# A change to a kernel

A Trainium2 kernel in raw Bass. Each change is traced through the code before it is run; then its result is given, and at the end why.

## The inputs

From the reference program:

~~~python
kernel_name = 'mk_decoder_preln_d2_seqx_r8_9b6d20'
~~~

The reference program's inputs, by name, type and shape:

~~~text
x: float32 [16, 128, 128]
ctx_1024: float32 [16, 77, 128]
mask_SxS2_bk1: bool [128, 77]
L0_attn_Wq: float32 [128, 128]
L0_attn_Wk: float32 [128, 128]
L0_attn_Wv: float32 [128, 128]
L0_attn_Wo: float32 [128, 128]
L0_xattn_W_q: float32 [128, 1024]
L0_xattn_W_k: float32 [128, 1024]
L0_xattn_W_v: float32 [128, 1024]
L0_xattn_W_o: float32 [1024, 128]
L0_ffn_weight: float32 [128, 128]
L0_ffn_bias: float32 [128]
L1_attn_Wg: float32 [128, 128]
L1_attn_bg: float32 [128]
L1_attn_Wv: float32 [128, 128]
L1_attn_bv: float32 [128]
L1_attn_Wd: float32 [128, 128]
L1_attn_bd: float32 [128]
L1_xattn_Wq: float32 [128, 128]
L1_xattn_bq: float32 [128]
L1_xattn_Wk: float32 [128, 128]
L1_xattn_bk: float32 [128]
L1_xattn_Wv: float32 [128, 128]
L1_xattn_bv: float32 [128]
L1_xattn_Wo: float32 [128, 128]
L1_xattn_bo: float32 [128]
L1_ffn_norm_gamma: float32 [128]
L1_ffn_slot_norm_gamma: float32 [128]
L1_ffn_slot_embeds: float32 [8, 64, 128]
L1_ffn_w1: float32 [8, 128, 512]
L1_ffn_b1: float32 [8, 512]
L1_ffn_w2: float32 [8, 512, 128]
L1_ffn_b2: float32 [8, 128]
~~~

## The kernel

This version passes the check below. Parts that the changes do not touch are left out, as marked.

~~~python
from collections import namedtuple
from contextlib import ExitStack
import numpy as np
import concourse.bass as bass
from concourse import mybir
F32, BF16, F16, I32, U8 = (mybir.dt.float32, mybir.dt.bfloat16, mybir.dt.float16, mybir.dt.int32, mybir.dt.uint8)
FP8 = mybir.dt.float8e4
ALU = mybir.AluOpType
ACT = mybir.ActivationFunctionType
AX = mybir.AxisListType
B, S, D = 16, 128, 128
H, DK = 16, 8
HD = 64
C2 = 77
NG, HG = 4, 4
NCH = H * HD // 128
E, SL, HID = 8, 64, 512
NHC = HID // 128
HEADS = (6, 5, 5)
FIRST = (0, 6, 11)
COLS = H * C2
PC = 10
# ... lines 23 to 28 left out
AHEAD = 12
BG, BV, BD, BQ, GAMMA, SGAMMA, BVX, B1 = range(8)
N_ROWS = B1
def wait(eng, sem, value):
    if isinstance(value, int) and value <= 0:
        return
    eng.wait_ge(sem, value)
def inside(k, n):
    return not isinstance(k, int) or 0 <= k < n
def valid(b):
    return inside(b, B)
# ... lines 40 to 48 left out
def Sems(nc, ctx, prefix, names):
    return namedtuple("Sems", names)(*[ctx.enter_context(nc.semaphore(f"{prefix}_{n}")) for n in names.split()])
# ... lines 51 to 64 left out
SCALE_STEPS, RMS_STEPS = 4, 8
def scale_step(dve, m, first, last, step, rms=False):
# ... lines 67 to 70 left out
    var, veps, rstd, tmp, ssq = m.mv[:, cut, 1], m.veps[:, cut], m.rstd[:, cut], m.tmp16[:, cut], m.ssq[:, cut]
# ... lines 72 to 88 left out
def row_scale(dve, m, first, last, rms=False):
    for step in range(RMS_STEPS):
        scale_step(dve, m, first, last, step, rms)
STATS_OF = ("first", "self", "wide", "lin", "scan", "cross")
def row_stats(dve, m, b):
    dve.bn_stats(m.bn[:, b, :], m.x[:, b, :]).then_inc(m.s_stats, 1)
def stats_done(dve, m, stage, n):
    dve.wait_ge(m.s_stats, B * STATS_OF.index(stage) + n)
def normalise(dve, m, out, b, **how):
    return dve.tensor_scalar(out, m.x[:, b, :], m.mv[:, b, 0:1], m.rstd[:, bass.ds(b, 1)], ALU.subtract, ALU.mult, **how)
# ... lines 99 to 104 left out
def load_block(nc, ctx, m, d):
    s = Sems(nc, ctx, "ld", "ident self_w rot ones")
    rows = (d.L1_attn_bg, d.L1_attn_bv, d.L1_attn_bd, d.L1_xattn_bq, d.L1_ffn_norm_gamma, d.L1_ffn_slot_norm_gamma,
# ... lines 108 to 110 left out
        def _(sp):
            for g in range(4):
                sp.dma_start(m.x[:, 4 * g:4 * g + 4, :], d.x[4 * g:4 * g + 4].rearrange("b t f -> t b f")).then_inc(m.s_x[g], 16)
            sp.dma_start(m.headmask[:, :], d.headmask).then_inc(m.s_first, 16)
            sp.dma_start(m.quarter[:, :], d.quarter).then_inc(m.s_first, 16)
            sp.dma_start(m.wo0[:, :], d.L0_attn_Wo).then_inc(m.s_first, 16)
        @block.scalar
        def _(act):
            act.dma_start(m.ident[:, :], d.ident).then_inc(s.ident, 16)
            act.dma_start(m.wqk[:, 0, :], d.L0_attn_Wq).then_inc(s.self_w, 16)
            act.dma_start(m.wqk[:, 1, :], d.L0_attn_Wk).then_inc(s.self_w, 16)
            act.dma_start(m.wv0[:, :], d.L0_attn_Wv).then_inc(m.s_first, 16)
            act.dma_start(m.rope[:, :, :, :], d.rope).then_inc(m.s_first, 16)
            act.wait_ge(s.ones, 1)
            act.activation(m.scrap[:, :], m.ones[:, 0:1], ACT.Exp).then_inc(s.ones, 1)
        @block.gpsimd
        def _(pool):
            pool.memset(m.causal[:, :, :], 0.0).then_inc(m.s_causal, 1)
            pool.wait_ge(m.s_causal, 1)
            pool.affine_select(out=m.causal[:, :, :], in_=m.causal[:, :, :], compare_op=ALU.is_ge, fill=MASKED, base=0,
                               pattern=[[0, HG], [-1, 128]], channel_multiplier=1).then_inc(m.s_causal, 1)
# ... lines 132 to 147 left out
    def loads(sp):
# ... lines 149 to 166 left out
def keys_block(nc, ctx, m):
# ... lines 168 to 170 left out
    with ExitStack() as tmp, nc.Block() as block:
        sb = lambda n, sh, dt: tmp.enter_context(nc.sbuf_tensor(n, sh, dt))
# ... lines 173 to 187 left out
        def _(pe):
# ... lines 189 to 195 left out
            for n in range(6):
                i, half = divmod(n, 2)
# ... lines 198 to 202 left out
            for n in range(8):
                kind, half, odd = n // 4, n // 2 % 2, n % 2
                rows = slice(64 * odd, 64 * odd + 64)
# ... lines 206 to 228 left out
        def _(act):
# ... lines 230 to 234 left out
            act.activation(m.vec[:, :], pW[:, 0:NV], ACT.Copy).then_inc(s.vec_c, 1)
            for n in range(6):
                i, half = divmod(n, 2)
                act.wait_ge(s.turn, n + 1)
                act.activation(wT[:, i, 4 * half:4 * half + 4, :], ps[n % 4][:, :].rearrange("p (c n) -> p c n", c=4),
                               ACT.Copy).then_inc(s.turned, 1)
            for n in range(8):
                kind, half, odd = n // 4, n // 2 % 2, n % 2
                act.wait_ge(s.fold, n + 1)
                own = bass.ds(8 * half + odd, 4, 2)
                act.activation((m.score_w if kind == 0 else m.value_w)[:, own, :], pF[odd][:, :, :], ACT.Copy,
                               scale=float(HD) ** -0.5 if kind == 0 else 1.0).then_inc(s.folded, 1)
            for g in range(B // KB):
                act.wait_ge(s.kT, g + 1)
                act.activation(m.ck[:, 1, KB * g:KB * g + KB, :], ps[g][:, 0:KB * C2].rearrange("p (b k) -> p b k", b=KB),
                               ACT.Copy).then_inc(s.kTc, 1)
            act.wait_ge(s.wt, 1)
            act.activation(m.ffn_wT[:, :], pW[:, 0:128], ACT.Copy).then_inc(s.vec_c, 1)
            act.wait_ge(s.sn_t, 1)
            act.wait_ge(s.prep, 3)
            act.activation(m.snT[:, :], pSn[:, :], ACT.Copy, scale=m.gg[:, 0:1]).then_inc(s.vec_c, 1)
            act.wait_ge(s.bias, 1)
            act.activation(m.cross_bias[:, :], pF[0][:, 0, :], ACT.Copy).then_inc(s.biasc, 1)
# ... lines 258 to 262 left out
        def _(dve):
# ... lines 264 to 268 left out
            link(dve.tensor_scalar(w8[:, 1, :], w_clip[:, 1, :], 0.5, None, ALU.mult, saturate=False))
            link(dve.tensor_copy(w_val[:, 0, :], w8[:, 0, :]))
            link(dve.tensor_scalar(w_val[:, 1, :], w8[:, 1, :], 2.0, None, ALU.mult))
            link(dve.tensor_tensor(w_big[:, :], m.w_raw[:, :], m.w_raw[:, :], ALU.mult))
            link(dve.tensor_scalar(w_big[:, :], w_big[:, :], 128.0 ** 2, None, ALU.is_gt))
            dve.copy_predicated(w_val[:, 0, :], w_big[:, :].bitcast(I32), w_val[:, 1, :]).then_inc(s.prep, 1)
            link(dve.tensor_tensor(slots2[:, :, :], m.slots[:, :, :], m.slots[:, :, :], ALU.mult))
            link(dve.tensor_reduce(ss[:, :], slots2[:, :, :], AX.X, ALU.add))
            link(dve.tensor_scalar(ss[:, :], ss[:, :], 1e-24, None, ALU.max))
            rsqrt_seed(dve, link, rs[:, :], ss[:, :])
            for _ in range(3):
                rsqrt_newton(dve, link, rs[:, :], ss[:, :], t4[:, :])
            link(dve.tensor_scalar(rs[:, :], rs[:, :], float(D) ** 0.5, None, ALU.mult))
            dve.tensor_tensor(slots2[:, :, :], m.slots[:, :, :], rs[:, :].unsqueeze(2).broadcast_to([128, 4, 128]),
                              ALU.mult).then_inc(s.prep, 1)
            dve.wait_ge(s.vec_c, 1)
            dve.tensor_tensor(m.gg[:, :], m.vec[:, GAMMA:GAMMA + 1], m.vec[:, SGAMMA:SGAMMA + 1], ALU.mult).then_inc(s.prep, 1)
            dve.tensor_copy(bv_rows[:, :], m.vec[:, BVX:BVX + 1].broadcast_to([128, 128])).then_inc(s.bvb, 1)
            dve.tensor_scalar(m.half_b[:, 0:1], m.vec[:, BG:BG + 1], 0.5, None, ALU.mult).then_inc(s.bf, 1)
            dve.tensor_scalar(m.half_b[:, 1:2], m.vec[:, BD:BD + 1], 0.5, None, ALU.mult).then_inc(s.bf, 1)
            dve.tensor_scalar(m.half_b[:, 2:3], m.vec[:, BQ:BQ + 1], float(DK) ** -0.5, None, ALU.mult).then_inc(s.bf, 1)
# ... lines 290 to 296 stand in the diff
    PSCALE = 2048.0
    W = 3 * DK + 1
    with ExitStack() as tmp, nc.Block() as block:
        sb = lambda n, sh, dt=F32: tmp.enter_context(nc.sbuf_tensor(f"cross_{n}", sh, dt))
        pb = lambda n, sh, dt=F32: tmp.enter_context(nc.psum_tensor(f"cross_{n}", sh, dt))
        xn, xnT = sb("xn", [128, 2, 128]), sb("xnT", [128, 128])
        qk = sb("qk", [128, 2, 128])
        kmask = sb("kmask", [128, 2, H, C2])
        vx = sb("vx", [128, 3, H, W], BF16)
        vf, vr = sb("vf", [128, 2, H, DK]), sb("vr", [128, H, DK])
        prob = sb("prob", [128, NG, HG, K])
        p1, p2 = sb("p1", [128, NG, HG, 128], F16), sb("p2", [128, NG, HG, 128], F16)
        mx = sb("mx", [128, 2, HG])
        rec = sb("rec", [128, H])
        raw, att, attT = sb("raw", [128, 128]), sb("att", [128, 128]), sb("attT", [128, 128])
        pS = [pb(f"pS{i}", [128, 512]) for i in range(3)]
        pT = [pb(f"pT{i}", [128, HG, 128]) for i in range(2)]
        pX, pO, pY = pb("pX", [128, 4, 128]), pb("pO", [128, 512]), pb("pY", [128, 128])
        XT, Q, V, AT = (pX[:, i, :] for i in range(4))
        SC = lambda v: pS[v % 3][:, 0:HG * K].rearrange("p (a b) -> p a b", a=HG)
        O = pO[:, 0:H * W].rearrange("p (h w) -> p h w", h=H)
        heads = lambda x: x.rearrange("p (h w) -> p h w", h=H)
        N = B + 4
        group = lambda v: 0 <= v < NG * B
        @block.tensor
        def _(pe):
            def score(v):
                if group(v):
                    b, g = divmod(v, NG)
                    wait(pe, s.q, b + 1)
                    wait(pe, s.km, v + 1)
                    wait(pe, s.ex, v - 2)
                    pe.matmul(SC(v), qk[:, b % 2, :], kmask[:, b % 2, HG * g:HG * g + HG, :], start=True, stop=True).then_inc(s.sc, 1)
            def turn(v):
                if group(v):
                    wait(pe, s.ex, v + 1)
                    wait(pe, s.ptc, v - 1)
                    for i in range(HG):
                        ins = pe.transpose(pT[v % 2][0:K, i, :], prob[:, v % NG, i, :], m.ident[:, :])
                    ins.then_inc(s.pt, 1)
            def weigh(v):
                if group(v):
                    b, g = divmod(v, NG)
                    wait(pe, s.ptc, v + 1)
                    if g == 0:
                        wait(pe, s.vx, 4 * b + 5)
                        wait(pe, s.red, 2 * b)
# ... lines 344 to 347 left out
                    ins.then_inc(s.pv, 1)
            pe.wait_ge(s.xn, 1)
            pe.transpose(XT, xn[:, 0, :], m.ident[:, :]).then_inc(s.xt, 1)
# ... lines 351 to 384 left out
        def _(dve):
            def top(v):
                if group(v):
                    wait(dve, s.sc, v + 1)
                    wait(dve, s.ex, v - 1)
                    dve.tensor_reduce(mx[:, v % 2, :], SC(v), AX.X, ALU.max, negate=True).then_inc(s.mx, 1)
            def rest(v):
                if group(v):
                    g = v % NG
                    wait(dve, s.pt1, v + 1)
                    wait(dve, s.pv, v - 3)
                    dve.scalar_tensor_tensor(out=p2[0:K, g, :, :], in0=pT[v % 2][0:K, :, :], scalar=PSCALE,
                                             in1=p1[0:K, g, :, :], op0=ALU.mult, op1=ALU.subtract).then_inc(s.ptc, 1)
# ... lines 398 to 436 left out
        def _(pool):
            def pieces(t):
                value, out = vf[0:K, t % 2, :, :], vx[0:K, t % 3, :, :]
                wait(pool, s.vf, t + 1)
                wait(pool, s.pv, 4 * (t - 2))
                pool.tensor_copy(out[:, :, 0:DK], value).then_inc(s.vx, 1)
                wait(pool, s.vx, 4 * t + 2)
                pool.tensor_tensor(vr[0:K, :, :], value, out[:, :, 0:DK], ALU.subtract).then_inc(s.vx, 1)
                wait(pool, s.vx, 4 * t + 3)
                pool.tensor_copy(out[:, :, DK:2 * DK], vr[0:K, :, :]).then_inc(s.vx, 1)
                wait(pool, s.vx, 4 * t + 4)
                pool.tensor_tensor(out[:, :, 2 * DK:3 * DK], vr[0:K, :, :], out[:, :, DK:2 * DK], ALU.subtract).then_inc(s.vx, 1)
            pool.memset(vx[:, :, :, W - 1:W], 1.0).then_inc(s.vx, 1)
            for t in range(N):
                q = t % 2
                if valid(t - 3):
                    wait(pool, s.red, 2 * (t - 2))
                    wait(pool, s.ot, t - 3)
                    pool.tensor_tensor(heads(att[:, :]), heads(raw[:, :]), rec[:, :].unsqueeze(2).broadcast_to([128, H, DK]),
                                       ALU.mult).then_inc(s.nrm, 1)
                if valid(t):
                    for g in range(NG):
                        own = slice(HG * g, HG * g + HG)
                        wait(pool, s.sc, 4 * (t - 2) + g + 1)
                        pool.tensor_tensor(kmask[:, q, own, :], m.ck[:, 1, t, :].unsqueeze(1).broadcast_to([128, HG, C2]),
                                           m.headmask[:, own].unsqueeze(2).broadcast_to([128, HG, C2]), ALU.mult).then_inc(s.km, 1)
                    pieces(t)
                    wait(pool, s.xn, t + 1)
                    pool.tensor_tensor(m.x[:, t, :], m.x[:, t, :], m.cross_bias[:, :], ALU.add).then_inc(s.xb, 1)
        @block.scalar
        def _(act):
            def expo(v):
                if group(v):
                    wait(act, s.mx, v + 1)
                    wait(act, s.pt, v - 3)
                    for i in range(HG):
                        ins = act.activation(prob[:, v % NG, i, :], SC(v)[:, i, :], ACT.Exp, bias=mx[:, v % 2, i:i + 1])
                    ins.then_inc(s.ex, 1)
            def half(v):
                if group(v):
                    wait(act, s.pt, v + 1)
                    wait(act, s.pv, v - 3)
                    act.activation(p1[0:K, v % NG, :, :], pT[v % 2][0:K, :, :], ACT.Copy, scale=PSCALE).then_inc(s.pt1, 1)
            for t in range(N):
                v = NG * (t - 1)
                if valid(t):
                    wait(act, s.xt, t + 1)
                    wait(act, s.proj, t)
                    act.activation(xnT[:, :], XT, ACT.Copy).then_inc(s.xtc, 1)
                expo(v)
                half(v - 2)
                if valid(t):
                    wait(act, s.proj, t + 1)
                    wait(act, s.sc, 4 * (t - 1))
                    act.activation(qk[:, t % 2, :], Q, ACT.Identity, bias=m.half_b[:, 2:3],
                                   scale=float(DK) ** -0.5).then_inc(s.q, 1)
                expo(v + 1)
                half(v - 1)
                if valid(t):
                    wait(act, s.vp, t + 1)
                    wait(act, s.vx, 4 * (t - 2) + 5)
                    act.activation(vf[0:K, t % 2, :, :], heads(V[0:K, :]), ACT.Copy).then_inc(s.vf, 1)
                expo(v + 2)
                half(v)
                if valid(t - 3):
                    wait(act, s.ot, t - 2)
                    wait(act, s.y, t - 3)
# ... lines 504 to 691 stand in the diff
                if valid(t - 3):
                    wait(pool, s.red, 2 * (t - 2))
# ... lines 694 to 764 stand in the diff
def chunk_pieces(i):
    lo, hi = 128 * i, min(128 * i + 128, B * C2)
    for b in range(lo // C2, (hi - 1) // C2 + 1):
        k0, k1 = max(lo, C2 * b) - C2 * b, min(hi, C2 * b + C2) - C2 * b
        cut = k0 + (k1 - k0) // 16 * 16
        for first, end in ((k0, cut), (cut, k1)):
            if first < end:
                yield b, first, end, C2 * b + first - lo
def stores_until(i):
    return sum(len(list(chunk_pieces(k))) for k in range(i % 2, i + 1, 2))
def last_chunk(b):
    return (C2 * b + C2 - 1) // 128
def values_before(t):
    return 4 + sum(VALUES_IN[:t])
def values_in(t):
    return VALUES_IN[t] if t < len(VALUES_IN) else 0
def wide_attention(nc, ctx, m, d):
    s = Sems(nc, ctx, "wide", "xn xt xtc key_made key_kept key_kept_act value_made value_kept sc mx ex sum rec nrm pt ptc y res zero")
    stored = [ctx.enter_context(nc.semaphore(f"wide_stored{i}")) for i in range(2)]
    loaded = [ctx.enter_context(nc.semaphore(f"wide_loaded{i}")) for i in range(DEEP)]
    mixed_dram = nc.dram_tensor("wide_mixed_hbm", (B, H, C2, 128), F32).ap()
    with ExitStack() as tmp, nc.Block() as block:
        sb = lambda n, sh, dt=F32: tmp.enter_context(nc.sbuf_tensor(f"wide_{n}", sh, dt))
        pb = lambda n, sh, dt=F32: tmp.enter_context(nc.psum_tensor(f"wide_{n}", sh, dt))
        xn, xnT = sb("xn", [128, 2, 128]), sb("xnT", [128, 2, 128])
# ... lines 790 to 792 left out
        prob, probT = sb("prob", [128, 2, PC * 128]), sb("probT", [128, 2, PC, 128])
        mx, sums, rec = sb("mx", [128, 2, H]), sb("sums", [128, 2, H]), sb("rec", [128, 2, H])
        pS = [pb(f"pS{i}", [128, 512]) for i in range(3)]
        pT = [pb(f"pT{i}", [128, 4, 128]) for i in range(2)]
        pK, pV = pb("pK", [128, 512]), pb("pV", [128, 512])
        pX = pb("pX", [128, 4, 128])
        XT, Y = pX[:, 0, :], pX[:, 1, :]
        SC = lambda g: pS[g][:, 0:HEADS[g] * C2].rearrange("p (a b) -> p a b", a=HEADS[g])
        own = lambda g: slice(FIRST[g], FIRST[g] + HEADS[g])
        heads = lambda t, g: prob[:, t % 2, C2 * FIRST[g]:C2 * (FIRST[g] + HEADS[g])].rearrange("p (a b) -> p a b", a=HEADS[g])
        ctxT = m.ck[:, 0, :, :].rearrange("p b k -> p (b k)")
        N = B + 2
# ... lines 805 to 817 left out
        def fold_values(pe, n):
            i, k = divmod(n, 4)
            rows = min(128, B * C2 - 128 * i)
# ... lines 821 to 825 left out
        def keep_keys(dve, n):
            group, h = divmod(n, H)
# ... lines 828 to 835 left out
        def keep_values(act, n):
            i, k = divmod(n, 4)
            rows = min(128, B * C2 - 128 * i)
# ... lines 839 to 844 left out
        def _(sp):
            for i in range(CHUNKS):
# ... lines 847 to 850 left out
                for b in range(B):
                    if last_chunk(b) == i:
# ... lines 853 to 856 left out
                        rows = mixed_dram[b].rearrange("h k f -> (h k) f")
# ... lines 858 to 862 left out
        def _(pe):
            def scores(t, g):
                wait(pe, s.ex, 3 * (t - 1) + g + 1)
                pe.matmul(SC(g), xnT[:, t % 2, :], keys[:, t // GB % 2, t % GB, own(g), :], start=True, stop=False)
                pe.matmul(SC(g), m.ident16[:, :], m.xmask[:, 0:HEADS[g], :], start=False, stop=True).then_inc(s.sc, 1)
            def turn(b, g):
                v = 3 * b + g
                wait(pe, s.nrm, v + 1)
                wait(pe, s.ptc, v - 1)
                lo, hi = PARTS[g]
                for c in range(lo, hi):
                    ins = pe.transpose(pT[v % 2][:, c - lo, :], prob[:, b % 2, 128 * c:128 * c + 128], m.ident[:, :])
                ins.then_inc(s.pt, 1)
# ... lines 876 to 938 left out
        def _(dve):
            def top(t, g):
                wait(dve, s.sc, 3 * t + g + 1)
                wait(dve, s.ex, 3 * (t - 2) + g + 1)
                dve.tensor_reduce(mx[:, t % 2, own(g)], SC(g), AX.X, ALU.max, negate=True).then_inc(s.mx, 1)
# ... lines 944 to 987 left out
        def _(pool):
            for p in range(2):
                pool.memset(prob[:, p, COLS:PC * 128], 0.0).then_inc(s.zero, 1)
            pool.wait_ge(s.zero, 2)
            for t in range(B):
                for g in range(3):
                    wait(pool, s.rec, 3 * t + g + 1)
                    pool.tensor_tensor(heads(t, g), heads(t, g), rec[:, t % 2, own(g)].unsqueeze(2).broadcast_to([128, HEADS[g], C2]),
                                       ALU.mult).then_inc(s.nrm, 1)
        @block.scalar
        def _(act):
            def expo(t, g):
                wait(act, s.mx, 3 * t + g + 1)
                wait(act, s.pt, 3 * (t - 1))
                for j in range(HEADS[g]):
                    h = FIRST[g] + j
                    ins = act.activation(prob[:, t % 2, C2 * h:C2 * h + C2], SC(g)[:, j, :], ACT.Exp, bias=mx[:, t % 2, h:h + 1])
                ins.then_inc(s.ex, 1)
# ... lines 1006 to 1040 left out
def linear_and_scan(nc, ctx, m):
    l = Sems(nc, ctx, "lin", "x8 xb xt xtc y yc yb res")
    s = Sems(nc, ctx, "scan", "xn xt xtc pr thd th inp a h ht res")
    LG, G = 4, 2
    LS, NS = B // LG, B // G
    with ExitStack() as tmp, nc.Block() as block:
        sb = lambda n, sh, dt=F32: tmp.enter_context(nc.sbuf_tensor(f"ls_{n}", sh, dt))
        pb = lambda n, sh: tmp.enter_context(nc.psum_tensor(f"ls_{n}", sh, F32))
        x8, xb, xbT = sb("x8", [128, 2, LG, 128], FP8), sb("xb", [128, 2, LG, 128], BF16), sb("xbT", [128, 2, LG, 128], BF16)
        y16, yb = sb("y16", [128, 2, LG, 128], F16), sb("yb", [128, 2, LG, 128])
        xn, xnT = sb("xn", [128, 2, G, 128]), sb("xnT", [128, 2, G, 128])
# ... lines 1052 to 1124 left out
        def _(pool):
            for t in range(LS):
                q = t % 2
                wait(pool, l.yc, t + 1)
                wait(pool, l.res, t - 1)
                pool.tensor_tensor(yb[:, q, :, :], y16[:, q, :, :], m.ffn_bias[:, :].unsqueeze(1).broadcast_to([128, LG, 128]),
                                   ALU.add).then_inc(l.yb, 1)
            for k in range(NS):
                wait(pool, s.thd, k + 1)
                wait(pool, s.h, k - 1)
                pool.tensor_scalar(a[:, k % 2, :, :], th[:, k % 2, 2, :, :], 0.499, 0.5, ALU.mult, ALU.add).then_inc(s.a, 1)
# ... lines 1136 to 1196 left out
        sb = lambda n, sh, dt=F32: tmp.enter_context(nc.sbuf_tensor(f"rt_{n}", sh, dt))
        pb = lambda n: tmp.enter_context(nc.psum_tensor(f"rt_{n}", [128, 4, 128], F32))
        xn, xnT = sb("xn", [128, 4, 128]), sb("xnT", [128, 2, 128])
# ... lines 1200 to 1206 left out
        N = B + 3
        @block.sync
        def _(sp):
            sp.dma_start(m.b2[:, :, :], d.L1_ffn_b2.partition_broadcast(128)).then_inc(m.s_b2, 16)
            for e in range(2):
                load_expert(sp, m, d, e, e)
# ... lines 1213 to 1278 left out
        def _(pool):
            def body(t, p):
                q = p
                if valid(t):
                    wait(pool, s.rd, t + 1)
                    pool.tensor_tensor(dispT[:, q, :, :], dispT[:, q, :, :], rd[:, q, :].unsqueeze(2).broadcast_to([128, 4, 128]),
                                       ALU.mult).then_inc(s.dn, 1)
            for t in range(B):
                body(t, t % 2)
# ... lines 1288 to 1316 left out
def load_expert(sp, m, d, e, q, first=True, second=True):
# ... lines 1318 to 1321 left out
def experts(nc, ctx, m, d):
# ... lines 1323 to 1325 left out
    with ExitStack() as tmp, nc.Block() as block:
        sb = lambda n, sh, dt=F32: tmp.enter_context(nc.sbuf_tensor(f"ex_{n}", sh, dt))
# ... lines 1328 to 1341 left out
        def _(sp):
            with sp.Fori(1, E // 2) as r:
                for q in range(2):
                    e = 2 * r + q
                    sp.wait_ge(s.h, 8 * (e - 1))
                    load_expert(sp, m, d, e, q, second=False)
                    sp.wait_ge(s.eo, 2 * (e - 1))
                    load_expert(sp, m, d, e, q, first=False)
# ... lines 1350 to 1374 left out
        def _(act):
            def body(e, q, pair):
                if inside(e, E):
                    wait(act, s.eo, 2 * (e - 1))
                    wait(act, s.b1, e + 1)
                    for c in range(NHC):
                        for k in range(2):
                            n = 2 * c + k
                            wait(act, s.h, 8 * e + n + 1)
                            act.activation(hT[:, q, c, 512 * k:512 * k + 512], pH[n % 4][:, :], ACT.Gelu,
                                           bias=b1[:, q, c:c + 1]).then_inc(s.hc, 1)
            run(act, body)
        @block.vector
        def _(dve):
            dve.wait_ge(m.s_b2, 16)
            def body(e, q, pair):
# ... lines 1391 to 1394 left out
                if inside(e1, E):
                    for r in range(2):
                        wait(dve, s.eo, 2 * e1 + r + 1)
                        for i in range(2):
                            rows, own = slice(SL * i, SL * i + SL), slice(SL * q1, SL * q1 + SL)
# ... lines 1400 to 1404 left out
def combine(nc, ctx, m, out):
    s = Sems(nc, ctx, "cb", "rc y res out")
    NC = ES // 128
    with ExitStack() as tmp, nc.Block() as block:
        sb = lambda n, sh, dt=F32: tmp.enter_context(nc.sbuf_tensor(f"cb_{n}", sh, dt))
        pb = lambda n: tmp.enter_context(nc.psum_tensor(f"cb_{n}", [128, 128], F32))
        rc = sb("rc", [128, B])
        res = sb("res", [128, B, 128])
        pY = [pb(f"pY{i}") for i in range(4)]
        @block.tensor
        def _(pe):
            for b in range(B):
                wait(pe, s.res, b - 3)
                for c in range(NC):
                    ins = pe.matmul(pY[b % 4][:, :], m.combT[:, b, c, :], m.eo[:, c, b // 8, b // 2 % 4, b % 2, :],
                                    start=c == 0, stop=c == NC - 1)
                ins.then_inc(s.y, 1)
        @block.vector
        def _(dve):
            dve.reciprocal(rc[:, :], m.comb_sum[:, :]).then_inc(s.rc, 1)
            dve.wait_ge(s.rc, 1)
            for b in range(B):
                dve.wait_ge(s.y, b + 1)
                dve.scalar_tensor_tensor(out=res[:, b, :], in0=pY[b % 4][:, :], scalar=rc[:, b:b + 1], in1=m.x[:, b, :],
                                         op0=ALU.mult, op1=ALU.add).then_inc(s.res, 1)
        @block.sync
        def _(sp):
            for k in range(4):
                sp.wait_ge(s.res, 4 * k + 4)
                sp.dma_start(out[4 * k:4 * k + 4].rearrange("b t f -> t b f"), res[:, 4 * k:4 * k + 4, :]).then_inc(s.out, 16)
            sp.wait_ge(s.out, 64)
def decoder_program(nc, d, out):
    ctx = ExitStack()
    with ctx:
        m = Memory()
        sb = lambda n, sh, dt=F32: ctx.enter_context(nc.sbuf_tensor(n, sh, dt))
        sem = lambda n: ctx.enter_context(nc.semaphore(n))
# ... lines 1442 to 1444 left out
        m.ident, m.ident16, m.ones = sb("ident_s", [128, 128]), sb("ident16", [128, 128], BF16), sb("ones", [128, 4 * C2])
# ... lines 1446 to 1448 left out
        m.half_b, m.gg = sb("half_b", [128, 3]), sb("gg", [128, 1])
# ... lines 1450 to 1452 left out
        m.wq1, m.wv1, m.wo1 = sb("wq1", [128, 128]), sb("wv1", [128, 128]), sb("wo1", [128, 128])
        m.bo1 = sb("bo1", [1, 128])
        m.s_first, m.s_rest, m.s_causal, m.s_link = sem("first_weights"), sem("rest"), sem("causal"), sem("link")
        m.s_x, m.s_stats = [sem(f"x{g}") for g in range(4)], sem("stats")
        m.link_count, m.all_rest = [0], 0
        with ExitStack() as attn:
            sa = lambda n, sh, dt=F32: attn.enter_context(nc.sbuf_tensor(n, sh, dt))
            m.ck = sa("ck", [128, 2, B, C2])
            m.cross_bias = sa("cross_bias", [128, 128])
            m.headmask, m.quarter = sa("headmask_s", [128, H]), sa("quarter_s", [128, HG])
            with ExitStack() as first:
                sf = lambda n, sh, dt=F32: first.enter_context(nc.sbuf_tensor(n, sh, dt))
                m.wqk, m.rope = sf("wqk", [128, 4, 128]), sf("rope_s", [128, 2, 2, 128])
                m.wv0, m.wo0 = sf("wv0", [128, 128]), sf("wo0", [128, 128])
                m.causal, m.xmask = sf("causal", [128, HG, 128], BF16), sf("xmask", [128, max(HEADS), C2], BF16)
                m.score_w, m.value_w = sf("score_w", [128, H, 128]), sf("value_w", [128, H, 128])
                with ExitStack() as raw:
                    sr = lambda n, sh, dt=F32: raw.enter_context(nc.sbuf_tensor(n, sh, dt))
                    m.ctx_raw = sr("ctx_raw", [C2, B, D])
                    m.vec_rows = sr("vec_rows", [N_ROWS + E * NHC, 128])
                    m.w_raw, m.mask8 = sr("ffn_w_raw", [128, 128]), sr("mask8", [128, C2], U8)
                    m.wk_wide, m.wk_narrow, m.bk_row = sr("wk_wide", [128, H * HD]), sr("wk_narrow", [128, 128]), sr("bk_row", [1, 128])
                    m.wq_wide, m.wv_wide = sr("wq_wide", [128, H * HD]), sr("wv_wide", [128, H * HD])
# ... lines 1476 to 1482 stand in the diff
            cross_attention(nc, ctx, m)
        m.combT, m.comb_sum = sb("combT", [128, B, ES // 128, 128]), sb("comb_sum", [128, B])
        m.slotsT = sb("slotsT", [128, E, B, SL])
        m.w1, m.w2, m.b2 = sb("w1", [128, 2, HID]), sb("w2", [128, 2, NHC, 128]), sb("b2", [128, E, 128])
        m.s_w1, m.s_w2, m.s_b2 = [sem("w1a"), sem("w1b")], [sem("w2a"), sem("w2b")], sem("b2")
        route(nc, ctx, m, d)
        m.eo = sb("eo", [128, E // 2, 2, 4, 2, 128])
        experts(nc, ctx, m, d)
        combine(nc, ctx, m, out)
def shape_constants():
    inv = (1.0 / np.float32(10000.0) ** (np.arange(0, DK, 2, dtype=np.float32) / np.float32(DK))).astype(np.float32)
    theta = (np.arange(S, dtype=np.float32)[:, None] * inv[None, :]).astype(np.float32)
    cos = np.repeat(np.cos(theta), 2, axis=-1).T
    sin = np.repeat(np.sin(theta), 2, axis=-1).T
    scale = np.float32(1.0) / np.sqrt(np.float32(DK))
    rope = np.empty((D, 2, 2, S), np.float32)
    for i, table in enumerate((cos, sin)):
        rope[:, i, 0] = np.tile(table, (H, 1)) * scale
        rope[:, i, 1] = np.tile(table, (H, 1))
    headmask = np.arange(D)[:, None] // DK == np.arange(H)[None, :]
    quarter = np.arange(D)[:, None] // DK % HG == np.arange(HG)[None, :]
    return {"ident": np.eye(128, dtype=np.float32), "rope": rope, "headmask": headmask.astype(np.float32),
            "quarter": quarter.astype(np.float32)}
# ... lines 1506 to 1525 left out
~~~

## The check

Each version is built for the chip and then run in the instruction-level simulator with its race detector on. The run must end, and the outputs must be finite and agree with the reference within bounds. A version can fail by a data race, a semaphore race, a deadlock, NaN or inf, wrong values, a read of memory that it has not written, or a refusal by the build. The simulator fills memory that was never written with NaN and refuses most reads of bytes that still belong to an earlier tile.

## Change 1, to the kernel above

~~~diff
--- before.py
+++ after.py
@@ -290,7 +290,7 @@
             for i in range(max(HEADS)):
                 dve.tensor_scalar(m.xmask[:, i, :], m.mask8[:, :], MASKED, None, ALU.mult).then_inc(s.bf, 1)
             dve.wait_ge(s.bf, 3 + max(HEADS))
-            row_scale(dve, m, AHEAD, B)
+            row_scale(dve, m, B // 2, B)
 def cross_attention(nc, ctx, m):
     s = Sems(nc, ctx, "cross", "xn xt xtc proj q km vp vf vx sc mx ex pt pt1 ptc pv red nrm ot otc y res xb")
     K = C2
@@ -504,188 +504,156 @@
                     act.activation(attT[:, :], AT, ACT.Copy).then_inc(s.otc, 1)
                 expo(v + 3)
                 half(v + 1)
-def quarter_attention(nc, ctx, m, name, K, cross, loads=None):
-    s = Sems(nc, ctx, name, "xn xt xtc proj q km vp vf vx sc mx ex pt pt1 ptc pv red nrm ot otc y yc res "
-             + ("xb" if cross else "rope"))
-    wv, wo = (m.wv1, m.wo1) if cross else (m.wv0, m.wo0)
+def self_attention(nc, ctx, m, loads):
+    s = Sems(nc, ctx, "self", "xn xt xtc proj q km vp vf vx sc mx ex pt pt1 ptc pv red nrm ot otc y yc res rope")
     PSCALE = 2048.0
     W = 3 * DK + 1
     with ExitStack() as tmp, nc.Block() as block:
-        sb = lambda n, sh, dt=F32: tmp.enter_context(nc.sbuf_tensor(f"{name}_{n}", sh, dt))
-        pb = lambda n, sh, dt=F32: tmp.enter_context(nc.psum_tensor(f"{name}_{n}", sh, dt))
+        sb = lambda n, sh, dt=F32: tmp.enter_context(nc.sbuf_tensor(f"self_{n}", sh, dt))
+        pb = lambda n, sh, dt=F32: tmp.enter_context(nc.psum_tensor(f"self_{n}", sh, dt))
         xn, xnT = sb("xn", [128, 2, 128]), sb("xnT", [128, 2, 128])
         rot = sb("rot", [128, 2, 2, 128])
         qk = sb("qk", [128, 2, 2, 128])
-        kmask = sb("kmask", [128, 2, HG, K])
+        kmask = sb("kmask", [128, 2, HG, S])
         vx = sb("vx", [128, 3, H, W], BF16)
         vf, vr = sb("vf", [128, 2, H, DK]), sb("vr", [128, H, DK])
-        prob = sb("prob", [128, NG, HG, K])
+        prob = sb("prob", [128, NG, HG, S])
         p1, p2 = sb("p1", [128, NG, HG, 128], F16), sb("p2", [128, NG, HG, 128], F16)
-        mx = sb("mx", [128, 2, HG])
+        mx = sb("mx", [128, NG, HG])
         rec = sb("rec", [128, H])
         raw, att, attT, y = sb("raw", [128, 128]), sb("att", [128, 128]), sb("attT", [128, 128]), sb("y", [128, 2, 128])
-        pS = [pb(f"pS{i}", [128, 512]) for i in range(3)]
+        pS = [pb(f"pS{i}", [128, HG, S]) for i in range(3)]
         pT = [pb(f"pT{i}", [128, HG, 128]) for i in range(2)]
         pP, pX, pO = pb("pP", [128, 4, 128]), pb("pX", [128, 4, 128]), pb("pO", [128, 512])
         XT, V, AT, Y = (pX[:, i, :] for i in range(4))
-        SC = lambda v: pS[v % 3][:, 0:HG * K].rearrange("p (a b) -> p a b", a=HG)
+        SC = lambda v: pS[v % 3][:, :, :]
         O = pO[:, 0:H * W].rearrange("p (h w) -> p h w", h=H)
         heads = lambda x: x.rearrange("p (h w) -> p h w", h=H)
-        N = B + 4
-        group = lambda v: 0 <= v < NG * B
+        N = B + 6
         @block.tensor
         def _(pe):
             pe.wait_ge(m.s_causal, 2)
-            def score(v):
-                b, g = divmod(v, NG)
-                rows = slice(32 * g, 32 * g + 32)
+            def scores(b, k):
+                if not valid(b):
+                    return
+                first = NG * b + 2 * k
                 wait(pe, s.q, b + 1)
                 wait(pe, s.km, b + 1)
-                wait(pe, s.ex, v - 2)
-                return pe.matmul(SC(v), qk[rows, b % 2, 0, :], kmask[rows, b % 2, :, :], start=True, stop=cross)
-            def scores(v):
-                if not group(v):
-                    return
-                if cross:
-                    score(v).then_inc(s.sc, 1)
-                elif v % 2 == 0:
-                    score(v)
-                    score(v + 1)
-                    for u in (v, v + 1):
-                        pe.matmul(SC(u), m.ident16[:, :], m.causal[:, :, :], start=False, stop=True).then_inc(s.sc, 1)
-            def turn(v):
-                if group(v):
+                wait(pe, s.ex, first - 1)
+                for v in (first, first + 1):
+                    rows = slice(32 * (v % NG), 32 * (v % NG) + 32)
+                    pe.matmul(SC(v), qk[rows, b % 2, 0, :], kmask[rows, b % 2, :, :], start=True, stop=False)
+                for v in (first, first + 1):
+                    pe.matmul(SC(v), m.ident16[:, :], m.causal[:, :, :], start=False, stop=True).then_inc(s.sc, 1)
+            def turn(b, g):
+                if valid(b):
+                    v = NG * b + g
                     wait(pe, s.ex, v + 1)
                     wait(pe, s.ptc, v - 1)
                     for i in range(HG):
-                        ins = pe.transpose(pT[v % 2][0:K, i, :], prob[:, v % NG, i, :], m.ident[:, :])
+                        ins = pe.transpose(pT[v % 2][:, i, :], prob[:, g, i, :], m.ident[:, :])
                     ins.then_inc(s.pt, 1)
-            def weigh(v):
-                if group(v):
-                    b, g = divmod(v, NG)
-                    wait(pe, s.ptc, v + 1)
+            def weigh(b, g):
+                if valid(b):
+                    wait(pe, s.ptc, NG * b + g + 1)
                     if g == 0:
                         wait(pe, s.vx, 4 * b + 5)
                         wait(pe, s.red, 2 * b)
                     for i in range(HG):
                         h = HG * g + i
-                        pe.matmul(O[:, h, :], p1[0:K, g, i, :], vx[0:K, b % 3, h, :], start=True, stop=False)
-                        ins = pe.matmul(O[:, h, :], p2[0:K, g, i, :], vx[0:K, b % 3, h, :], start=False, stop=True)
+                        pe.matmul(O[:, h, :], p1[:, g, i, :], vx[:, b % 3, h, :], start=True, stop=False)
+                        ins = pe.matmul(O[:, h, :], p2[:, g, i, :], vx[:, b % 3, h, :], start=False, stop=True)
                     ins.then_inc(s.pv, 1)
-            pe.wait_ge(s.xn, 1)
-            pe.transpose(XT, xn[:, 0, :], m.ident[:, :]).then_inc(s.xt, 1)
             for t in range(N):
-                v = NG * (t - 1)
-                scores(v)
-                turn(v - 2)
-                weigh(v - 4)
+                turn(t - 3, 3)
+                scores(t - 2, 1)
+                if valid(t - 4):
+                    wait(pe, s.nrm, t - 3)
+                    wait(pe, s.vf, min(t, B))
+                    wait(pe, s.yc, t - 4)
+                    pe.transpose(AT, att[:, :], m.ident[:, :]).then_inc(s.ot, 1)
+                weigh(t - 3, 0)
+                turn(t - 2, 0)
+                weigh(t - 3, 1)
+                if valid(t - 4):
+                    wait(pe, s.otc, t - 3)
+                    pe.matmul(Y, attT[:, :], m.wo0[:, :], start=True, stop=True).then_inc(s.y, 1)
+                weigh(t - 3, 2)
+                turn(t - 2, 1)
+                weigh(t - 3, 3)
+                if valid(t):
+                    wait(pe, s.xn, t + 1)
+                    wait(pe, s.vf, t)
+                    wait(pe, s.yc, t - 3)
+                    pe.transpose(XT, xn[:, t % 2, :], m.ident[:, :]).then_inc(s.xt, 1)
+                scores(t - 1, 0)
                 if valid(t):
                     wait(pe, s.xtc, t + 1)
-                    if cross:
-                        wait(pe, s.q, t)
-                        pe.matmul(pP[:, 0, :], m.wq1[:, :], xnT[:, t % 2, :], start=True, stop=True).then_inc(s.proj, 1)
-                    else:
-                        wait(pe, s.rope, 2 * t)
-                        for i in range(4):
-                            ins = pe.matmul(pP[:, i, :], m.wqk[:, i, :], xnT[:, t % 2, :], start=True, stop=True)
-                        ins.then_inc(s.proj, 1)
-                scores(v + 1)
-                turn(v - 1)
-                weigh(v - 3)
-                if valid(t):
-                    wait(pe, s.yc, t - 3)
-                    pe.matmul(V[0:K, :], m.ck[:, 0, t, :] if cross else xnT[:, t % 2, :], wv[:, :],
-                              start=True, stop=True).then_inc(s.vp, 1)
-                scores(v + 2)
-                turn(v)
-                weigh(v - 2)
-                if valid(t - 3):
-                    wait(pe, s.nrm, t - 2)
-                    wait(pe, s.vf, min(t + 1, B))
-                    wait(pe, s.yc, t - 3)
-                    pe.transpose(AT, att[:, :], m.ident[:, :]).then_inc(s.ot, 1)
-                scores(v + 3)
-                turn(v + 1)
-                weigh(v - 1)
-                if valid(t - 3):
-                    wait(pe, s.otc, t - 2)
-                    pe.matmul(Y, attT[:, :], wo[:, :], start=True, stop=True).then_inc(s.y, 1)
-                if valid(t + 1):
-                    wait(pe, s.xn, t + 2)
-                    wait(pe, s.vf, t + 1)
-                    pe.transpose(XT, xn[:, (t + 1) % 2, :], m.ident[:, :]).then_inc(s.xt, 1)
+                    wait(pe, s.rope, 2 * t)
+                    for i in range(4):
+                        ins = pe.matmul(pP[:, i, :], m.wqk[:, i, :], xnT[:, t % 2, :], start=True, stop=True)
+                    ins.then_inc(s.proj, 1)
+                    pe.matmul(V, xnT[:, t % 2, :], m.wv0[:, :], start=True, stop=True).then_inc(s.vp, 1)
+                turn(t - 2, 2)
         @block.vector
         def _(dve):
-            def top(v):
-                if group(v):
+            def top(b, g):
+                if valid(b):
+                    v = NG * b + g
                     wait(dve, s.sc, v + 1)
-                    wait(dve, s.ex, v - 1)
-                    dve.tensor_reduce(mx[:, v % 2, :], SC(v), AX.X, ALU.max, negate=True).then_inc(s.mx, 1)
-            def rest(v):
-                if group(v):
-                    g = v % NG
+                    wait(dve, s.ex, v - 3)
+                    dve.tensor_reduce(mx[:, g, :], SC(v), AX.X, ALU.max, negate=True).then_inc(s.mx, 1)
+            def rest(b, g):
+                if valid(b):
+                    v = NG * b + g
                     wait(dve, s.pt1, v + 1)
                     wait(dve, s.pv, v - 3)
-                    dve.scalar_tensor_tensor(out=p2[0:K, g, :, :], in0=pT[v % 2][0:K, :, :], scalar=PSCALE,
-                                             in1=p1[0:K, g, :, :], op0=ALU.mult, op1=ALU.subtract).then_inc(s.ptc, 1)
-            normalise(dve, m, xn[:, 0, :], 0).then_inc(s.xn, 1)
+                    dve.scalar_tensor_tensor(out=p2[:, g, :, :], in0=pT[v % 2][:, :, :], scalar=PSCALE, in1=p1[:, g, :, :],
+                                             op0=ALU.mult, op1=ALU.subtract).then_inc(s.ptc, 1)
             for t in range(N):
-                v = NG * (t - 1)
-                if t == B:
-                    stats_done(dve, m, name, AHEAD)
+                if valid(t):
+                    wait(dve, s.xt, t - 1)
+                    normalise(dve, m, xn[:, t % 2, :], t).then_inc(s.xn, 1)
+                top(t - 2, 3)
+                rest(t - 2, 0)
+                if t == 2:
+                    for step in range(2):
+                        scale_step(dve, m, 4, B, step)
+                top(t - 1, 0)
+                rest(t - 2, 1)
+                top(t - 1, 1)
                 if valid(t - 3):
                     wait(dve, s.pv, 4 * (t - 2))
                     wait(dve, s.nrm, t - 3)
                     dve.reciprocal(rec[:, :], O[:, :, W - 1]).then_inc(s.red, 1)
                     dve.tensor_reduce(heads(raw[:, :]), O[:, :, 0:3 * DK].rearrange("p h (j w) -> p h w j", j=3), AX.X,
                                       ALU.add).then_inc(s.red, 1)
-                top(v)
-                rest(v - 3)
-                top(v + 1)
-                if valid(t) and not cross:
+                if valid(t):
                     wait(dve, s.proj, t + 1)
                     wait(dve, s.q, t)
                     dve.tensor_tensor(rot[:, 0, :, :], pP[:, 0:2, :], m.rope[:, 0, :, :], ALU.mult).then_inc(s.rope, 1)
                     dve.tensor_tensor(rot[:, 1, :, :], pP[:, 2:4, :], m.rope[:, 1, :, :], ALU.mult).then_inc(s.rope, 1)
-                if t == 0 and not cross:
+                if t == 0:
                     first_stats(dve, m, 4, B)
-                rest(v - 2)
-                if t == 1:
-                    for step in range(2):
-                        scale_step(dve, m, B // 2 if cross else 4, B, step)
-                top(v + 2)
-                if valid(t + 1):
-                    wait(dve, s.xt, t)
-                    normalise(dve, m, xn[:, (t + 1) % 2, :], t + 1).then_inc(s.xn, 1)
-                rest(v - 1)
-                top(v + 3)
-                if valid(t - 4):
-                    wait(dve, s.res, t - 3)
-                    row_stats(dve, m, t - 4)
-                rest(v)
-                if t == 1:
+                if t == 2:
                     for step in range(2, SCALE_STEPS):
-                        scale_step(dve, m, B // 2 if cross else 4, B, step)
-                if t == B:
-                    row_scale(dve, m, 0, AHEAD, rms=cross)
-            stats_done(dve, m, name, B)
-        if loads is not None:
-            @block.sync
-            def _(sp):
-                loads(sp)
+                        scale_step(dve, m, 4, B, step)
+                rest(t - 2, 2)
+                top(t - 1, 2)
+                rest(t - 2, 3)
+                if valid(t - 5):
+                    wait(dve, s.res, t - 4)
+                    row_stats(dve, m, t - 5)
+                if B // 2 + 5 <= t < B // 2 + 5 + SCALE_STEPS:
+                    if t == B // 2 + 5:
+                        stats_done(dve, m, "self", B // 2)
+                    scale_step(dve, m, 0, B // 2, t - B // 2 - 5)
+            stats_done(dve, m, "self", B)
+        @block.sync
+        def _(sp):
+            loads(sp)
         @block.gpsimd
         def _(pool):
-            def pieces(t):
-                value, out = vf[0:K, t % 2, :, :], vx[0:K, t % 3, :, :]
-                wait(pool, s.vf, t + 1)
-                wait(pool, s.pv, 4 * (t - 2))
-                pool.tensor_copy(out[:, :, 0:DK], value).then_inc(s.vx, 1)
-                wait(pool, s.vx, 4 * t + 2)
-                pool.tensor_tensor(vr[0:K, :, :], value, out[:, :, 0:DK], ALU.subtract).then_inc(s.vx, 1)
-                wait(pool, s.vx, 4 * t + 3)
-                pool.tensor_copy(out[:, :, DK:2 * DK], vr[0:K, :, :]).then_inc(s.vx, 1)
-                wait(pool, s.vx, 4 * t + 4)
-                pool.tensor_tensor(out[:, :, 2 * DK:3 * DK], vr[0:K, :, :], out[:, :, DK:2 * DK], ALU.subtract).then_inc(s.vx, 1)
             pool.memset(vx[:, :, :, W - 1:W], 1.0).then_inc(s.vx, 1)
             for t in range(N):
                 q = t % 2
@@ -694,71 +662,67 @@
                     wait(pool, s.ot, t - 3)
                     pool.tensor_tensor(heads(att[:, :]), heads(raw[:, :]), rec[:, :].unsqueeze(2).broadcast_to([128, H, DK]),
                                        ALU.mult).then_inc(s.nrm, 1)
+                if valid(t):
+                    wait(pool, s.rope, 2 * t + 2)
+                    wait(pool, s.sc, 4 * (t - 1))
+                    pool.tensor_tensor(qk[:, q, :, :], rot[:, 0, :, :], rot[:, 1, :, :], ALU.add).then_inc(s.q, 1)
+                    wait(pool, s.q, t + 1)
+                    pool.tensor_tensor(kmask[:, q, :, :], qk[:, q, 1, :].unsqueeze(1).broadcast_to([128, HG, S]),
+                                       m.quarter[:, :].unsqueeze(2).broadcast_to([128, HG, S]), ALU.mult).then_inc(s.km, 1)
+                    value, out = vf[:, q, :, :], vx[:, t % 3, :, :]
+                    wait(pool, s.vf, t + 1)
+                    wait(pool, s.pv, 4 * (t - 2))
+                    pool.tensor_copy(out[:, :, 0:DK], value).then_inc(s.vx, 1)
+                    wait(pool, s.vx, 4 * t + 2)
+                    pool.tensor_tensor(vr[:, :, :], value, out[:, :, 0:DK], ALU.subtract).then_inc(s.vx, 1)
+                    wait(pool, s.vx, 4 * t + 3)
+                    pool.tensor_copy(out[:, :, DK:2 * DK], vr[:, :, :]).then_inc(s.vx, 1)
+                    wait(pool, s.vx, 4 * t + 4)
+                    pool.tensor_tensor(out[:, :, 2 * DK:3 * DK], vr[:, :, :], out[:, :, DK:2 * DK], ALU.subtract).then_inc(s.vx, 1)
                 if valid(t - 4):
                     wait(pool, s.yc, t - 3)
                     pool.tensor_tensor(m.x[:, t - 4, :], m.x[:, t - 4, :], y[:, q, :], ALU.add).then_inc(s.res, 1)
-                if valid(t):
-                    if cross:
-                        k = m.ck[:, 1, t, :]
-                    else:
-                        wait(pool, s.rope, 2 * t + 2)
-                        wait(pool, s.sc, 4 * (t - 1))
-                        pool.tensor_tensor(qk[:, q, :, :], rot[:, 0, :, :], rot[:, 1, :, :], ALU.add).then_inc(s.q, 1)
-                        wait(pool, s.q, t + 1)
-                        k = qk[:, q, 1, :]
-                    wait(pool, s.sc, 4 * (t - 1))
-                    pool.tensor_tensor(kmask[:, q, :, :], k.unsqueeze(1).broadcast_to([128, HG, K]),
-                                       m.quarter[:, :].unsqueeze(2).broadcast_to([128, HG, K]), ALU.mult).then_inc(s.km, 1)
-                    pieces(t)
-                    if cross:
-                        wait(pool, s.xn, t + 1)
-                        pool.tensor_tensor(m.x[:, t, :], m.x[:, t, :], m.cross_bias[:, :], ALU.add).then_inc(s.xb, 1)
         @block.scalar
         def _(act):
-            def expo(v):
-                if group(v):
+            def expo(b, g):
+                if valid(b):
+                    v = NG * b + g
                     wait(act, s.mx, v + 1)
                     wait(act, s.pt, v - 3)
                     for i in range(HG):
-                        ins = act.activation(prob[:, v % NG, i, :], SC(v)[:, i, :], ACT.Exp, bias=mx[:, v % 2, i:i + 1])
+                        ins = act.activation(prob[:, g, i, :], SC(v)[:, i, :], ACT.Exp, bias=mx[:, g, i:i + 1])
                     ins.then_inc(s.ex, 1)
-            def half(v):
-                if group(v):
+            def half(b, g):
+                if valid(b):
+                    v = NG * b + g
                     wait(act, s.pt, v + 1)
                     wait(act, s.pv, v - 3)
-                    act.activation(p1[0:K, v % NG, :, :], pT[v % 2][0:K, :, :], ACT.Copy, scale=PSCALE).then_inc(s.pt1, 1)
-            for t in range(N + 1):
-                v = NG * (t - 1)
+                    act.activation(p1[:, g, :, :], pT[v % 2][:, :, :], ACT.Copy, scale=PSCALE).then_inc(s.pt1, 1)
+            for t in range(N):
+                half(t - 2, 0)
                 if valid(t):
                     wait(act, s.xt, t + 1)
                     wait(act, s.vp, t - 1)
                     act.activation(xnT[:, t % 2, :], XT, ACT.Copy).then_inc(s.xtc, 1)
-                if valid(t - 4):
-                    wait(act, s.y, t - 3)
-                    wait(act, s.xt, min(t + 1, B))
-                    wait(act, s.res, t - 5)
-                    act.activation(y[:, t % 2, :], Y, ACT.Copy).then_inc(s.yc, 1)
-                expo(v)
-                half(v - 2)
-                if valid(t) and cross:
-                    wait(act, s.proj, t + 1)
-                    wait(act, s.sc, 4 * (t - 1))
-                    act.activation(qk[:, t % 2, 0, :], pP[:, 0, :], ACT.Identity, bias=m.half_b[:, 2:3],
-                                   scale=float(DK) ** -0.5).then_inc(s.q, 1)
-                expo(v + 1)
-                half(v - 1)
+                half(t - 2, 1)
+                expo(t - 2, 3)
+                expo(t - 1, 0)
                 if valid(t):
                     wait(act, s.vp, t + 1)
                     wait(act, s.vx, 4 * (t - 2) + 5)
-                    act.activation(vf[0:K, t % 2, :, :], heads(V[0:K, :]), ACT.Copy).then_inc(s.vf, 1)
-                expo(v + 2)
-                half(v)
+                    act.activation(vf[:, t % 2, :, :], heads(V), ACT.Copy).then_inc(s.vf, 1)
+                half(t - 2, 2)
+                half(t - 2, 3)
+                expo(t - 1, 1)
                 if valid(t - 3):
                     wait(act, s.ot, t - 2)
                     wait(act, s.y, t - 3)
                     act.activation(attT[:, :], AT, ACT.Copy).then_inc(s.otc, 1)
-                expo(v + 3)
-                half(v + 1)
+                expo(t - 1, 2)
+                if valid(t - 3):
+                    wait(act, s.y, t - 2)
+                    wait(act, s.res, t - 4)
+                    act.activation(y[:, (t - 3) % 2, :], Y, ACT.Copy).then_inc(s.yc, 1)
 CHUNKS = (B * C2 + 127) // 128
 VALUES_IN = (4, 3, 3, 3, 3, 3, 2, 3, 3, 2, 2, 2, 2, 1)
 DEEP = 4
@@ -1476,7 +1440,7 @@
                     m.wo_wide = sr("wo_wide", [128, NCH, 128])
                     m.slots = sr("slots", [128, 4, 128])
                     loads = load_block(nc, ctx, m, d)
-                    quarter_attention(nc, ctx, m, "self", S, False, loads)
+                    self_attention(nc, ctx, m, loads)
                     keys_block(nc, ctx, m)
                 wide_attention(nc, ctx, m, d)
             linear_and_scan(nc, ctx, m)
~~~

### Trace

1. The diff, in order.
- keys block: `row_scale(dve, m, B // 2, B)` replaces start `AHEAD` (12 becomes 8); touches `mv`, `veps`, `rstd`.
- `quarter_attention` becomes `self_attention`; cross arms go; semaphores keep the `rope` set.
- Buffers: `mx` becomes `[128, NG, HG]`; `pS` becomes `[128, HG, S]`; K is S = 128; N is B + 6.
- PE: new order of `turn`, `scores`, `weigh`, AT, Y, XT, projections and V.
- DVE: `normalise` at trip t; tops and rests re-ordered; scale steps at t == 2 and t = 13..16.
- Pool: `pieces` inlined; the residual add moves last.
- ACT: `half`, `expo` and copies re-ordered; y copy now at t - 3.
- Call site: `self_attention(nc, ctx, m, loads)`.

2. Space and shapes. `mx` grows from 32 to 64 bytes per partition. `pS` is 4*128*4 = 2048 bytes, one bank. Banks: 3 pS + 2 pT + pP + pX + pO = 8, exactly the eight there are. The Pool instructions touch only SBUF buffers, as the PSUM page requires.

3. Score banks. `wait(pe, s.ex, first - 1)` precedes the pair first, first + 1. The later one reuses the slot of first - 2, whose `expo` raises `ex` to first - 1. For batch 0: k = 0 waits -1, k = 1 has first = 2 and waits 1, which is `expo(0,0)`, reader of slot 0 before v = 3 takes it. `expo` itself waits `mx` v + 1, so the DVE read is past too, and DVE and ACT do not read one pS bank together.

4. `mx` and `prob`. Slot g was last read by v - 4; `wait(dve, s.ex, v - 3)` covers it. `prob[g]` was last transposed at v - 4; `wait(act, s.pt, v - 3)` covers it. For p1 and p2, `pv` v - 3 covers `weigh` v - 4. pT[v % 2] is rewritten after `ptc` v - 1, the rest of v - 2, which waited for `pt1`.

5. pX holds XT, V, AT and Y in one bank, so any PE write beside an ACT read is a collision. PE writes at trip t: AT(t-4), Y(t-4), XT(t), V(t). ACT reads at trip t: XT(t), V(t), AT(t-3), Y(t-3). AT(t-4) waits `vf` min(t, B) and `yc` t - 4: at t = 8 the last reads before it are V(7), `vf` 8, and Y(4) is behind it. At t = 18, `vf` 16 is old, but `yc` 14 says Y(13) has been read, the last read before AT(14). Y waits `otc` t - 3, the read of AT(t-4). XT waits `vf` t and `yc` t - 3. V follows `xtc` t + 1. No write meets a pending read.

6. Remaining banks. pP: `rope` 2t before the next projections, and DVE reads after `proj` t + 1. pO: `weigh(b,0)` waits `red` 2b, both DVE reads of batch b - 1; DVE waits `pv` 4(t-2), all four groups of batch t - 3.

7. Can ACT trip t and PE trip t + 1 block each other? ACT's `half(t-2,3)` needs `turn(t-2,3)`, at the head of PE trip t + 1. That needs `expo(t-2,3)`, earlier on ACT, and `ptc` 4(t-2)+2, from `rest(t-2,1)`, before DVE's `rope` work. PE trip t must end: `turn(t-2,2)` needs `ex` 4(t-2)+3 from ACT trip t - 1 and `ptc` 4(t-2)+1 from `rest(t-2,0)`. It ends.

8. Then `scores(t-1,1)` needs `ex` 4(t-1)+1, `expo(t-1,0)`, ahead of `half(t-2,3)` on ACT. ACT's `ot` t - 2 is raised by AT in PE trip t + 1, which needs `nrm` t - 2 (Pool trip t), `vf` t + 1 (already passed on ACT) and `yc` t - 3 (ACT trip t - 1). Y in the same PE trip needs `otc` t - 2, issued by ACT before `expo(t-1,2)`. ACT's later wait, `y` t - 2, is met there.

9. DVE: `top(t-1,0)` needs `scores(t-1,0)` in PE trip t, behind XT, whose `xn` t + 1 comes first on DVE. XT's `yc` t - 3 comes from ACT trip t - 1, fed by Y in the middle of PE trip t, before XT. `top(t-1,2)` needs PE trip t + 1's scores; `rest(t-2,2)` is already issued before it, and the reduction that feeds `nrm` is also earlier. No cycle.

10. First and last trips. t = 0: xn, XT, xtc, proj, V, rope, q, km, vf all have zero-valued guards. t = 4: XT waits `yc` 1, given by ACT trip 3 after PE's trip-4 Y. Batch 15: last turn at t = 18, reduction and y copy at 18 for DVE and ACT, AT and Y at PE 19, residual at Pool 19, `row_stats` at 20. N = 22 reaches all.

11. Pool and reuse. `qk` and `kmask` slots wait `sc` 4(t-1), all scores of batch t - 2. `rot` is rewritten after `q` t. `vx[t % 3]` waits `pv` 4(t-2), batch t - 3. `vf[t % 2]` waits `vx` 4(t-2)+5: one memset plus four ops per batch gives exactly that. `vr` is rewritten after `vx` 4t+2. `att` waits `ot` t - 3; `raw` waits `nrm` t - 3; `attT` waits `y` t - 3.

12. y index: ACT writes `(t - 3) % 2`; Pool at the next trip T reads T % 2 for batch T - 4, the same parity. The slot's earlier user is batch t - 5, and `res` t - 4 covers it. xnT waits `vp` t - 1 and xn waits `xt` t - 1, both the use two batches back.

13. Statistics. `stats_done(..., "self", 8)` waits 16 + 8 = 24 at t = 13; `row_stats(8)` has been issued, so batches 0..7 are included. Scale steps cover 0..7 at t = 13..16, while `normalise` reads rows 13..15 only: disjoint. The keys block then covers 8..15, so no row is lost. At the start, steps for rows 4..15 end at t = 2 and `normalise(4)` runs at t = 4. `first_stats` and the body of `scale_step` are left out; the printed callers use the same steps 0..3 in order.

14. Forecast. The riskiest new access is the AT transpose into the shared pX bank, ordered by `vf` min(t, B) with `yc` t - 4. Reuse counts and the cross-engine cycle both closed, so the version should meet no fault.

Verdict before the run: it passes the check (chance of passing: 91 in 100).

### Result

The version passed the check. It also gave the right result on a Trainium2 chip.

## Why change 1 passed

A near version failed with a data race:

~~~text
PsumBankConflict: PSUM bank conflict (core 0): PE WRITE(self_pX) and the earlier Activation READ(self_pX) both use PSUM bank 6, partitions 0-31, and nothing orders them: the earlier instruction is Activation instruction #388 and engine PE is only synchronized with Activation instructions through #387.
Prior Instruction I-3330 : ACT Activation wait:S[self_res]>=13 out=[dt.float32@self_y_set:[[256, 128], [1, 128]]] in=[dt.float32@self_pX_set+384:[[512, 128], [1, 128]], 0, 1, 0] func=ActivationFunctionType.Copy  update:S[self_yc]++1
[cut]
~~~

From that version to this one:

~~~diff
--- before.py
+++ after.py
@@ -571,4 +571,5 @@
                     wait(pe, s.nrm, t - 3)
                     wait(pe, s.vf, min(t, B))
+                    wait(pe, s.yc, t - 4)
                     pe.transpose(AT, att[:, :], m.ident[:, :]).then_inc(s.ot, 1)
                 weigh(t - 3, 0)
~~~

The place most easily broken is bank `self_pX`, which PE writes as XT, V, AT and Y while ACT reads them. The line that keeps it right is `wait(pe, s.yc, t - 4)` before `pe.transpose(AT, ...)`.

In the near version, without that line, the message shows a PE write on `self_pX` unordered against an ACT read. The read is a copy into `self_y` that waits `self_res` >= 13. By `wait(act, s.res, t - 4)` this is trip 17, the copy of Y(14). The message does not name the PE instruction; it is likely AT(15) at PE trip 19.

Up to t = 16, `vf` t is raised in ACT trip t - 1, after the copy of Y(t - 5). At t = 17 and 18 `min(t, B)` stays at 16, but `turn(t - 3, 3)` waits `ex` 60 and 64, whose ACT instructions follow the copies of Y(12) and Y(13). At t = 19 no turn is valid, and `nrm` 16 and `vf` 16 say nothing of the copy of Y(14). Now `yc` 15 does.

The PSUM page says that two engines on one bank and quadrant at once collide, even at different columns. The message applies the same rule to partitions 0-31. The chip run of the passing version gave the right result; no chip run of the near version is shown.

The trace in hindsight. Step 5 decided it, and step 14 named the right line.

Step 5: "Y(4) is behind it" is false. At t = 8, `vf` 8 comes from ACT trip 7, after the copy of Y(3) in trip 6; PE writes Y(4) only after AT(4). Its late example, t = 18, is true but was already covered by `ex` 64 from `turn(15, 3)`. The trip where the new wait alone decides, t = 19 with `yc` 15, was not traced.

Step 10: "all have zero-valued guards" is false. Only the reuse guards are zero or below; data waits such as `xn` and `xtc` need 1.

Step 13 rested partly on the omitted bodies of `first_stats` and `scale_step`. The pass settles those, and the deadlock question of steps 7 to 9, for the simulator run; the chip run also ended with the right result.

To carry over. When a software pipeline is re-ordered around a shared PSUM bank and a wait is clamped as in `min(t, B)`, trace the drain trips until no other wait on that engine is valid, and check that the last read of the bank is still ordered before the next PE write.
